# A change to a kernel

A Trainium2 kernel in raw Bass. Each change is traced through the code before it is run; then its result is given, and at the end why.

## The inputs

From the reference program:

~~~python
kernel_name = 'mk_xattn_ffn_d2_seqx_r8_8f30dc'
~~~

The reference program's inputs, by name, type and shape:

~~~text
x: float32 [8, 128, 512]
ctx_4096: float32 [8, 128, 512]
mask_Bx1x4096_ff1: float32 [8, 1, 512]
mask_1x1xSxS2_ff0: float32 [1, 1, 128, 128]
L0_xattn_Wq: float32 [64, 128]
L0_xattn_bq: float32 [64]
L0_xattn_Wk: float32 [64, 128]
L0_xattn_bk: float32 [64]
L0_xattn_Wv: float32 [64, 128]
L0_xattn_bv: float32 [64]
L0_xattn_Wo: float32 [128, 64]
L0_xattn_bo: float32 [128]
L0_ffn_w_gate: float32 [1376, 512]
L0_ffn_w_up: float32 [1376, 512]
L0_ffn_w_down: float32 [512, 1376]
L1_xattn_Wq: float32 [4096, 512]
L1_xattn_Wk: float32 [1024, 512]
L1_xattn_Wv: float32 [1024, 512]
L1_xattn_Wo: float32 [512, 4096]
L1_xattn_q_norm_w: float32 [128]
L1_xattn_k_norm_w: float32 [128]
L1_ffn_w12: float32 [1024, 512]
L1_ffn_b12: float32 [1024]
L1_ffn_w3: float32 [512, 512]
L1_ffn_b3: float32 [512]
~~~

## The kernel

This version passes the check below. Parts that the changes do not touch are left out, as marked.

~~~python
from contextlib import ExitStack
import concourse.bass as bass
from concourse import mybir
F32 = mybir.dt.float32
FR = mybir.dt.float32r
ACT = mybir.ActivationFunctionType
ALU = mybir.AluOpType
AX_X = mybir.AxisListType.X
P = 128
NB = 8
D = 512
KC = D // P
TOK = NB * P
HALF = TOK // 2
EPS = 1e-5
# ... lines 16 to 20 left out
KVH, GROUP, HD = 8, 4, 128
INTER = 1376
CH0 = (INTER + P - 1) // P
CH1 = D // P
def wait(eng, sem, value):
    if isinstance(value, int) and value <= 0:
        return
    eng.wait_ge(sem, value)
def build(nc, A, out):
    with ExitStack() as ctx:
# ... lines 31 to 34 left out
        ps = ctx.enter_context(nc.psum_tensor("ps", [P, 8, 512], F32))
# ... lines 36 to 38 left out
        ident = g_("ident", [P, P])
        ones_col = g_("ones_col", [P, 1])
        neghalf = g_("neghalf", [P, NB * 4])
        stats = g_("stats", [P, NB, 6])
        meanvar = g_("meanvar", [P, NB, 2])
        vareps = g_("vareps", [P, NB])
        rstd = g_("rstd", [P, NB])
        kT_dram = nc.dram_tensor("kT_scratch", (KVH, HD, TOK), F32, kind="Internal").ap()
        v_dram = nc.dram_tensor("v_scratch", (KVH, P, NB, HD), F32, kind="Internal").ap()
        with ExitStack() as l0:
# ... lines 49 to 93 left out
            gel_hi = a_("gel_hi", [E0, 2, 512], FR)
            gel_lo = a_("gel_lo", [E0, 2, 512], FR)
            delta0 = work0[:, 0].rearrange("p a s n -> p a (s n)")[:, 0:2]
        rest = ctx.enter_context(ExitStack())
# ... lines 98 to 114 stand in the diff
        pT_hi = r_("pT_hi", [P, 2, GROUP * P], FR)
        pT_lo = r_("pT_lo", [P, 2, GROUP * P], FR)
        mask1 = r_("mask1", [P, P])
        qvar = r_("qvar", [P, 4, GROUP])
        rq = r_("rq", [P, 2, 4, GROUP])
        negmax = r_("negmax", [P, NB, GROUP])
        psum1 = r_("psum1", [P, NB, GROUP])
        rden1 = r_("rden1", [P, NB, GROUP])
        b12 = r_("b12", [P, 2, CH1])
# ... lines 124 to 138 stand in the diff
            gT_lo = t_("gT_lo", [P, 2, 512], FR)
        names = """const_in x_in kvw_in0 kvw_in1 ctxT_in ctx_in mask_in maskb_ready maskb_in0 maskb_in1 kT_written v_written
            const_ready ident_zero ident_ready col_ready wst_hi_ready wst_lo_ready kvw_hi_ready kvw_lo_ready
            factor_ready stat_step l0_rstd_ready xn_ready xh_ready xl_ready th_ready tl_ready vaug_ready
            k_done k_copied ksum_ready krstd_step knorm_ready stack_done neghi_ready stack_ready v0_done
            v0_ready v_done v_copied kT_done kT_copied
# ... lines 145 to 154 stand in the diff
        FF = [{n: sem(f"ffn{i}_{n}") for n in (
# ... lines 156 to 161 stand in the diff
        def _(sp):
            for dst, src in ((wst_stage[:], A["wst"]), (stack_col[:, 0:6], A["stack_col"]), (wv0[:], A["wv0"]),
# ... lines 164 to 167 left out
            sp.dma_start(x[:], A["x"].rearrange("b p s -> p b s")).then_inc(S["x_in"], 16)
# ... lines 169 to 174 left out
            for c in range(2):
                sp.dma_start(ffn_stage[:, c], A["ffn0"][c]).then_inc(FF[0][f"w_in{c}"], 16)
            def l0_step(b, last=False):
                if not last:
                    sp.wait_ge(S["th_ready"], b + 1)
                    sp.wait_ge(S["tl_ready"], b + 1)
                    sp.dma_start(ctxT_stage[:], A["ctxT"][:, :, bass.ds((b + 1) * P, P)]).then_inc(S["ctxT_in"], 16)
# ... lines 182 to 200 left out
            def ffn_load(i, c, slot):
                sp.wait_ge(FF[i]["wlo_ready"], c - 1)
                sp.dma_start(ffn_stage[:, slot], A[f"ffn{i}"][bass.ds(c, 1)].rearrange("a p n -> p (a n)"))\
                  .then_inc(FF[i][f"w_in{slot}"], 16)
            ffn_load(0, 2, 0)
            sp.wait_ge(S["x0_ready"], NB)
            sp.dma_start(mask1[:], A["mask1"]).then_inc(S["att_const_in"], 16)
            sp.dma_start(b12[:], A["b12"]).then_inc(S["att_const_in"], 16)
            sp.dma_start(b3[:], A["b3"].partition_broadcast(P)).then_inc(S["att_const_in"], 16)
            sp.wait_ge(S["kT_written"], 16 * NB)
            sp.wait_ge(S["v_written"], 16 * NB)
            def att_load(g):
# ... lines 213 to 220 stand in the diff
                sp.dma_start(wo_stage[:], A["wo"][bass.ds(g, 1)].rearrange("a p h n -> p (a h) n"))\
                  .then_inc(S["wo_in"], 16)
            att_load(0)
            with sp.Fori(3, CH0 - 1, 2) as c:
                ffn_load(0, c, 1)
                ffn_load(0, c + 1, 0)
            with sp.Fori(1, KVH) as g:
                att_load(g)
            sp.wait_ge(FF[0]["wlo_ready"], CH0)
            for c in range(2):
                sp.dma_start(ffn_stage[:, c], A["ffn1"][c]).then_inc(FF[1][f"w_in{c}"], 16)
# ... lines 232 to 238 stand in the diff
        def _(pool):
            V = nc.gpsimd
            V.memset(ident[:], 0.0).then_inc(S["ident_zero"], 1)
            V.memset(neghalf[:], -0.5).then_inc(S["const_ready"], 1)
# ... lines 243 to 248 left out
            V.tensor_tensor(wst_lo[:], wst_stage[:], wst_hi[:].bitcast(F32), ALU.subtract).then_inc(S["wst_lo_ready"], 1)
            pool.wait_ge(S["const_ready"], 2)
            pool.wait_ge(S["stat_step"], 17)
            V.tensor_tensor(rstd[:], vareps[:], neghalf[:, 0:NB], ALU.pow).then_inc(S["l0_rstd_ready"], 1)
            def lows(b):
# ... lines 254 to 257 left out
                V.tensor_tensor(xn0_lo[:], xn0[:], xn0_hi[:].bitcast(F32), ALU.subtract).then_inc(S["xl_ready"], 1)
            lows(0)
            pool.wait_ge(S["kvw_hi_ready"], 1)
            V.tensor_tensor(wkv_lo[:, 0], kv_stage, wkv_hi[:, 0].bitcast(F32), ALU.subtract).then_inc(S["kvw_lo_ready"], 1)
            pool.wait_ge(S["kvw_hi_ready"], 2)
            V.tensor_tensor(wkv_lo[:, 1], kv_stage, wkv_hi[:, 1].bitcast(F32), ALU.subtract).then_inc(S["kvw_lo_ready"], 1)
            def l0_step(b, last=False):
                pool.wait_ge(S["krstd_step"], 2 * b + 1)
                V.tensor_tensor(krstd[:], kvar[:], neghalf[:, 0:KVH], ALU.pow).then_inc(S["krstd_step"], 1)
                pool.wait_ge(S["krstd_step"], 2 * b + 2)
                wait(pool, S["kT_done"], 2 * b)
                V.tensor_tensor(k_norm[:], k_raw[:], krstd[:].unsqueeze(2).broadcast_to([P, KVH, HD]), ALU.mult)\
                 .then_inc(S["knorm_ready"], 1)
                if not last:
                    lows(b + 1)
            l0_step(0)
# ... lines 274 to 289 stand in the diff
                        ffn_low(i, c + 1, 1)
                    ffn_low(i, n - 1, 0)
# ... lines 292 to 298 stand in the diff
                V.tensor_tensor(lo[:], stage[:], hi[:].bitcast(F32), ALU.subtract).then_inc(S[f"{name}_lo_ready"], 1)
            def q_rstd(g, half):
                pool.wait_ge(S["qvar_ready"], 2 * g + half + 1)
                V.tensor_tensor(rq[:, half], qvar[:], neghalf[:].rearrange("p (a b) -> p a b", b=GROUP)[:, 0:4],
                                ALU.pow).then_inc(S["rq_ready"], 1)
            def normalise(g, b):
                pool.wait_ge(S["rden_ready"], NB * g + b + 1)
                V.tensor_tensor(prob[:, b % 4], prob[:, b % 4],
# ... lines 307 to 313 stand in the diff
                    normalise(g, b)
                low("wo", wo_lo, wo_stage, wo_hi, g)
                q_rstd(g, 1)
                if not last:
                    low("wq", wq_lo, wq_stage, wq_hi, g + 1)
# ... lines 319 to 329 stand in the diff
            def copy(o, i):
                return nc.scalar.activation(o, i, ACT.Copy)
            act.wait_ge(S["const_in"], 16 * 8)
            copy(wst_hi[:], wst_stage[:]).then_inc(S["wst_hi_ready"], 1)
            copy(mask_sel[:], mask_sel_s[:]).then_inc(S["wst_hi_ready"], 1)
            copy(wo0_hi[:], wo0_stage[:]).then_inc(S["wo0_split"], 1)
            act.wait_ge(S["ctxT_in"], 16)
            copy(ctxT_hi[:], ctxT_stage[:]).then_inc(S["th_ready"], 1)
            act.wait_ge(S["xn_ready"], 1)
            copy(xn0_hi[:], xn0[:]).then_inc(S["xh_ready"], 1)
            act.wait_ge(S["kvw_in0"], 16)
            copy(wkv_hi[:, 0], kv_stage).then_inc(S["kvw_hi_ready"], 1)
            act.wait_ge(S["kvw_in1"], 16)
            copy(wkv_hi[:, 1], kv_stage).then_inc(S["kvw_hi_ready"], 1)
            act.wait_ge(S["col_ready"], 1)
            act.wait_ge(S["factor_ready"], 1)
            def evac_t0(pair, r):
                act.wait_ge(S["t0_done"], 4 * pair + r + 1)
                wait(act, S["pv0_done"], pair)
                copy(pT0[:, r], ps[:, 4 + r % 2].rearrange("p (s n) -> p s n", s=4)).then_inc(S["t0_by_act"], 1)
# ... lines 350 to 353 left out
            def l0_step(b, first=False, last=False):
# ... lines 355 to 382 left out
                if not last:
                    act.wait_ge(S["ctxT_in"], 16 * (b + 2))
                    copy(ctxT_hi[:], ctxT_stage[:]).then_inc(S["th_ready"], 1)
                    act.wait_ge(S["xn_ready"], b + 2)
                    copy(xn0_hi[:], xn0[:]).then_inc(S["xh_ready"], 1)
# ... lines 388 to 396 left out
            for b in range(NB):
# ... lines 398 to 400 left out
                nc.scalar.activation(gel[:, b % 2], ps[0:E0, b % 2], ACT.Gelu).then_inc(S["gelu_ready"], 1)
                act.wait_ge(S["gelu_ready"], b + 1)
# ... lines 403 to 412 stand in the diff
                wait(act, FF[i]["down_done"], NB * (c - 1))
                copy(ffn_hi[:, slot], ffn_stage[:, slot]).then_inc(FF[i]["whi_ready"], 1)
            def ffn_act(i, c, slot, prefetch):
                for half in range(2):
                    act.wait_ge(FF[i]["gu_done"], 2 * c + half + 1)
                    wait(act, FF[i]["gated_ready"], 2 * c + half - 1)
                    bias = b12[:, 0, c:c + 1] if i == 1 else 0.0
                    nc.scalar.activation(silu[:, half], ps[:, half], ACT.Silu, bias=bias)\
                      .then_inc(FF[i]["silu_ready"], 1)
                    act.wait_ge(FF[i]["gated_ready"], 2 * c + half + 1)
                    wait(act, FF[i]["down_done"], NB * (c - 1) + 4 + 4 * half)
# ... lines 424 to 456 stand in the diff
                    e = nc.scalar.activation(prob[:, b % 4, h], prob[:, b % 4, h], ACT.Exp,
                                             bias=negmax[:, b, h:h + 1], accum_out=psum1[:, b, h:h + 1])
                e.then_inc(S["exp_ready"], 1)
            def p_part(g, b):
# ... lines 461 to 514 stand in the diff
            V = nc.vector
# ... lines 516 to 518 left out
            V.tensor_tensor(stack_col[:, 6:10].rearrange("p (a b) -> p a b", b=2),
# ... lines 520 to 536 stand in the diff
                                meanvar[:, bass.ds(b, 1), 0:1].rearrange("p a s -> p (a s)"),
                                rstd[:, bass.ds(b, 1)], ALU.subtract, ALU.mult).then_inc(S["xn_ready"], 1)
# ... lines 539 to 542 left out
                wait(dve, S["stack_done"], 4 * b)
                V.tensor_scalar(mask_bias[:], mask_step[:], MASKED, None, ALU.add).then_inc(S["maskb_ready"], 1)
# ... lines 545 to 548 left out
            V.tensor_tensor(wo0_lo[:], wo0_stage[:], wo0_hi[:].bitcast(F32), ALU.subtract).then_inc(S["wo0_split"], 1)
            dve.wait_ge(S["kvw_lo_ready"], 2)
            def evac_t0(pair, r):
                dve.wait_ge(S["t0_done"], 4 * pair + r + 1)
                wait(dve, S["pv0_done"], pair)
# ... lines 554 to 608 left out
            def add0(b):
                dve.wait_ge(S["wo0_done"], b + 1)
                dve.wait_ge(S[f"maskb_in{b % 2}"], 16 * (b // 2 + 1))
                V.scalar_tensor_tensor(delta0[:, b % 2], ps[:, 2 + b % 2], bo0[:], mask_b[:, b % 2],
                                       ALU.add, ALU.mult).then_inc(S["delta0_ready"], 1)
                dve.wait_ge(S["delta0_ready"], b + 1)
                V.tensor_tensor(x[:, b], x[:, b], delta0[:, b % 2], ALU.add).then_inc(S["x0_ready"], 1)
            gel_low(0)
            for b in range(NB):
# ... lines 618 to 637 stand in the diff
                dve.wait_ge(FF[i]["silu_ready"], 2 * c + half + 1)
                bias = b12[:, 1, c:c + 1] if i == 1 else 0.0
                wait(dve, FF[i]["glo_ready"], 2 * c + half - 1)
                V.scalar_tensor_tensor(gated[:, half], ps[:, 2 + half], bias, silu[:, half], ALU.add, ALU.mult)\
                 .then_inc(FF[i]["gated_ready"], 1)
# ... lines 643 to 674 stand in the diff
                V.tensor_scalar(qvar[:], ps[:, 7, 0:16].rearrange("p (b h) -> p b h", b=4), 1.0 / HD, EPS,
                                ALU.mult, ALU.add).then_inc(S["qvar_ready"], 1)
            def soft(g, b):
                n = 8 * g + b
                dve.wait_ge(S["s_done"], n + 1)
                dve.wait_ge(S["rq_ready"], 2 * g + b // 4 + 1)
                wait(dve, S["t_done"], n - 3)
# ... lines 682 to 688 left out
            def denominators(g, b):
                n = 8 * g + b
                dve.wait_ge(S["exp_ready"], n + 1)
                V.reciprocal(rden1[:, b], psum1[:, b]).then_inc(S["rden_ready"], 1)
# ... lines 693 to 699 stand in the diff
                dve.wait_ge(S["ohi_ready"], n + 1)
                V.tensor_tensor(oT_lo[:, b % 4], ps[:, 5].rearrange("p (h n) -> p h n", h=GROUP),
                                oT_hi[:, b % 4].bitcast(F32), ALU.subtract).then_inc(S["olo_ready"], 1)
            def x_add(g, t):
                n = 8 * g + t
                dve.wait_ge(S["wo_done"], n + 1)
# ... lines 706 to 757 stand in the diff
            def three(o, w_hi, w_lo, m_hi, m_lo, start, stop):
                T.matmul(o, w_hi, m_hi, start=start, stop=False)
                T.matmul(o, w_hi, m_lo, start=False, stop=False)
                return T.matmul(o, w_lo, m_hi, start=False, stop=stop)
            def project(o, w, bank, done):
# ... lines 763 to 765 left out
                last.then_inc(S[done], 1)
            def scores(pair, q):
                wait(pe, S["sub0_ready"], pair)
# ... lines 769 to 776 left out
            def spread(pair, q, bank):
# ... lines 778 to 784 left out
                def times_v(r):
                    pe.wait_ge(S[("t0_by_act", "t0_by_dve")[r % 2]], 2 * pair + r // 2 + 1)
                    for s in range(4):
                        head, patch = 4 * (s // 2) + r, s % 2
                        last = T.matmul(pv[:, patch, head], pT0[:, r, s], v_aug[:, 2 * q + patch, head],
                                        start=True, stop=True)
                    return last
# ... lines 792 to 863 left out
            for b in range(NB):
                if b + 1 < NB:
                    turn_o(b + 1)
                pe.wait_ge(S["gello_ready"], b + 1)
# ... lines 868 to 881 stand in the diff
                    for k in range(KC):
                        cols = slice(u * D + k * P, u * D + (k + 1) * P)
# ... lines 884 to 890 stand in the diff
                    wait(pe, FF[i]["x_added"], NB * c + t - 3)
                    toks = slice((t % 4) * P, (t % 4 + 1) * P)
# ... lines 893 to 916 stand in the diff
                if h == 0:
                    wait(pe, S["qvar_ready"], 2 * g + half)
                for b in range(4):
                    last = T.matmul(ps[:, 7, 4 * b + h:4 * b + h + 1], q_sq[:, h, b * P:(b + 1) * P], ones_col[:],
                                    start=True, stop=True)
                last.then_inc(S["ss_done"], 1)
# ... lines 923 to 943 stand in the diff
                if b == 0:
                    pe.wait_ge(S["v_lo_ready"], g + 1)
                pe.wait_ge(S["ptlo_ready"], n + 1)
                wait(pe, S["olo_ready"], n)
                three(ps[:, 5], v_hi[:, b], v_lo[:, b], pT_hi[:, b % 2], pT_lo[:, b % 2], True, True)\
                    .then_inc(S["pv_done"], 1)
            def output(g, t, after_output=False):
                n = 8 * g + t
                if t == 0:
# ... lines 953 to 959 stand in the diff
                    last = three(ps[:, t % 2], oT_hi[:, t % 4, h], oT_lo[:, t % 4, h], wo_hi[:, h], wo_lo[:, h],
                                 h == 0, h == GROUP - 1)
                last.then_inc(S["wo_done"], 1)
# ... lines 963 to 981 stand in the diff
                    if j >= 1:
                        square_sums(g, 1, j - 1)
# ... lines 984 to 1024 stand in the diff
    import concourse.bacc as _bacc
    from concourse.bass_utils import run_bass_kernel_spmd as _run
    a = {k: np.asarray(v) for k, v in inputs.items()}
    def chunks(w, rows=P):
        return np.ascontiguousarray(w.T.reshape(-1, P, w.shape[0]).transpose(1, 0, 2))
# ... lines 1030 to 1049 left out
    def ffn(gate, up, down):
        n = -(-gate.shape[0] // P)
        o = np.zeros((n, P, 3 * D), np.float32)
        for u, w in enumerate((gate, up)):
            full = np.zeros((n * P, D), np.float32)
            full[:w.shape[0]] = w
            o[:, :, u * D:(u + 1) * D] = full.reshape(n, P, KC, P).transpose(0, 3, 2, 1).reshape(n, P, D)
        full = np.zeros((n * P, D), np.float32)
        full[:down.shape[1]] = down.T
        o[:, :, 2 * D:] = full.reshape(n, P, D)
        return o
# ... lines 1061 to 1095 left out
~~~

## The check

Each version is built for the chip and then run in the instruction-level simulator with its race detector on. The run must end, and the outputs must be finite and agree with the reference within bounds. A version can fail by a data race, a semaphore race, a deadlock, NaN or inf, wrong values, a read of memory that it has not written, or a refusal by the build. The simulator fills memory that was never written with NaN and refuses most reads of bytes that still belong to an earlier tile.

## Change 1, to the kernel above

~~~diff
--- before.py
+++ after.py
@@ -98,17 +98,15 @@
         r_ = alloc(rest)
         hT_hi = r_("hT_hi", [P, KC, TOK], FR)
         hT_lo = r_("hT_lo", [P, KC, TOK], FR)
-        xn = r_("xn", [P, 2, D])
+        xn = r_("xn", [P, 4, D])
         wq_stage = r_("wq_stage", [P, GROUP, KC, P])
         wo_stage = r_("wo_stage", [P, GROUP, D])
-        kT_stage = r_("kT_stage", [P, TOK])
+        kT = r_("kT", [P, TOK])
         v_stage = r_("v_stage", [P, NB, HD])
         wq_hi = r_("wq_hi", [P, GROUP, KC, P], FR)
         wq_lo = r_("wq_lo", [P, GROUP, KC, P], FR)
         wo_hi = r_("wo_hi", [P, GROUP, D], FR)
         wo_lo = r_("wo_lo", [P, GROUP, D], FR)
-        kT_hi = r_("kT_hi", [P, TOK], FR)
-        kT_lo = r_("kT_lo", [P, TOK], FR)
         v_hi = r_("v_hi", [P, NB, HD], FR)
         v_lo = r_("v_lo", [P, NB, HD], FR)
         prob = r_("prob", [P, 4, GROUP, P])
@@ -124,15 +122,14 @@
         b3 = r_("b3", [P, D])
         with ExitStack() as att:
             t_ = alloc(att)
-            qT_hi = t_("qT_hi", [P, GROUP, HALF], FR)
-            qT_lo = t_("qT_lo", [P, GROUP, HALF], FR)
+            qT = t_("qT", [P, GROUP, HALF])
             q_sq = t_("q_sq", [P, GROUP, HALF])
             oT_hi = t_("oT_hi", [P, 4, GROUP, P], FR)
             oT_lo = t_("oT_lo", [P, 4, GROUP, P], FR)
         with ExitStack() as ff:
             t_ = alloc(ff)
-            ffn_hi = t_("ffn_hi", [P, 2, 3 * D], FR)
-            ffn_lo = t_("ffn_lo", [P, 2, 3 * D], FR)
+            ffn_w = t_("ffn_w", [P, 2, 2, 3 * D], FR)
+            ffn_hi, ffn_lo = ffn_w[:, :, 0], ffn_w[:, :, 1]
             silu = t_("silu", [P, 2, 512])
             gated = t_("gated", [P, 2, 512])
             gT_hi = t_("gT_hi", [P, 2, 512], FR)
@@ -145,10 +142,10 @@
             s0_done max0_ready sub0_ready exp0_ready t0_done t0_by_act t0_by_dve pv0_done rden0_ready o0_ready
             oT0_done gelu_ready gelhi_ready gello_ready wo0_done delta0_ready x0_ready wo0_split
             wq_in wo_in kT_in v_in att_const_in out_written
-            wq_hi_ready wq_lo_ready wo_hi_ready wo_lo_ready kT_hi_ready kT_lo_ready v_hi_ready v_lo_ready
-            q_done sq_ready qhi_ready qlo_ready ss_done qvar_ready rq_step rq_ready
+            wq_hi_ready wq_lo_ready wo_hi_ready wo_lo_ready v_hi_ready v_lo_ready
+            q_done sq_ready q_copied ss_done qvar_ready rq_step rq_ready
             s_done masked_ready negmax_ready exp_ready rden_ready pn_ready
-            t_done pthi_ready ptlo_ready pv_done ohi_ready olo_ready wo_done x_added""".split()
+            t_done pthi_ready ptlo_ready pv_done ohi_ready olo_ready wo_done x_added result_ready""".split()
         S = {n: sem(n) for n in names}
         LN = [{n: sem(f"ln{i}_{n}") for n in ("step", "rstd_ready", "xn_ready", "t_done", "hi_ready", "lo_ready")}
               for i in range(3)]
@@ -156,6 +153,8 @@
             "w_in0", "w_in1", "whi_ready", "wlo_ready", "gu_done", "silu_ready", "gated_ready", "ghi_ready",
             "glo_ready", "down_done", "x_added")} for i in range(2)]
         A_BANK, B_BANK = 6, 7
+        T_BANKS = 4, 6
+        LN_BANKS = (((1, 3), (1, 3)), ((2, 3), (2, 3)), ((2, 3), (1, 3)))
         scores0 = ps[:, 0:4, :].rearrange("p a (s n) -> p a s n", s=4)
         block = ctx.enter_context(nc.Block())
         @block.sync
@@ -213,8 +212,8 @@
                 wait(sp, S["wq_lo_ready"], g)
                 sp.dma_start(wq_stage[:], A["wq"][bass.ds(g, 1)].rearrange("a p h k n -> p (a h) k n"))\
                   .then_inc(S["wq_in"], 16)
-                wait(sp, S["kT_lo_ready"], g)
-                sp.dma_start(kT_stage[:], kT_dram[bass.ds(g, 1)].rearrange("a p n -> p (a n)")).then_inc(S["kT_in"], 16)
+                wait(sp, S["s_done"], 8 * g)
+                sp.dma_start(kT[:], kT_dram[bass.ds(g, 1)].rearrange("a p n -> p (a n)")).then_inc(S["kT_in"], 16)
                 wait(sp, S["v_lo_ready"], g)
                 sp.dma_start(v_stage[:], v_dram[bass.ds(g, 1)].rearrange("a p b d -> p (a b) d")).then_inc(S["v_in"], 16)
                 wait(sp, S["wo_lo_ready"], g)
@@ -232,7 +231,7 @@
             for c in range(2, CH1):
                 ffn_load(1, c, c % 2)
             for t in range(NB):
-                sp.wait_ge(FF[1]["x_added"], NB * (CH1 - 1) + t + 1)
+                sp.wait_ge(S["result_ready"], t + 1)
                 sp.dma_start(out[t], x[:, t]).then_inc(S["out_written"], 16)
             sp.wait_ge(S["out_written"], 16 * NB)
         @block.gpsimd
@@ -274,16 +273,20 @@
             with pool.Fori(1, NB - 1) as b:
                 l0_step(b)
             l0_step(NB - 1, last=True)
-            def ln_rstd(i):
-                pool.wait_ge(LN[i]["step"], 17)
-                V.tensor_tensor(rstd[:], vareps[:], neghalf[:, 0:NB], ALU.pow).then_inc(LN[i]["rstd_ready"], 1)
+            def ln_rstd(i, half):
+                pool.wait_ge(LN[i]["step"], 9 * half + 9)
+                tiles = slice(4 * half, 4 * half + 4)
+                V.tensor_tensor(rstd[:, tiles], vareps[:, tiles], neghalf[:, tiles], ALU.pow)\
+                 .then_inc(LN[i]["rstd_ready"], 1)
             def ffn_low(i, c, slot):
                 pool.wait_ge(FF[i]["whi_ready"], c + 1)
                 V.tensor_tensor(ffn_lo[:, slot], ffn_stage[:, slot], ffn_hi[:, slot].bitcast(F32), ALU.subtract)\
                  .then_inc(FF[i]["wlo_ready"], 1)
             def ffn(i, n):
-                for c in range(2):
-                    ffn_low(i, c, c)
+                ln_rstd(2 * i, 0)
+                ffn_low(i, 0, 0)
+                ln_rstd(2 * i, 1)
+                ffn_low(i, 1, 1)
                 if n > 4:
                     with pool.Fori(2, n - 1, 2) as c:
                         ffn_low(i, c, 0)
@@ -292,7 +295,6 @@
                 else:
                     for c in range(2, n):
                         ffn_low(i, c, c % 2)
-            ln_rstd(0)
             ffn(0, CH0)
             def low(name, lo, stage, hi, g):
                 pool.wait_ge(S[f"{name}_hi_ready"], g + 1)
@@ -307,7 +309,6 @@
                                 rden1[:, b].unsqueeze(2).broadcast_to([P, GROUP, P]), ALU.mult)\
                  .then_inc(S["pn_ready"], 1)
             def att_step(g, last=False):
-                low("kT", kT_lo, kT_stage, kT_hi, g)
                 q_rstd(g, 0)
                 low("v", v_lo, v_stage, v_hi, g)
                 for b in range(4):
@@ -319,11 +320,11 @@
                 for b in range(4, 8):
                     normalise(g, b)
             low("wq", wq_lo, wq_stage, wq_hi, 0)
-            ln_rstd(1)
+            ln_rstd(1, 0)
+            ln_rstd(1, 1)
             with pool.Fori(0, KVH - 1) as g:
                 att_step(g)
             att_step(KVH - 1, last=True)
-            ln_rstd(2)
             ffn(1, CH1)
         @block.scalar
         def _(act):
@@ -403,10 +404,11 @@
                 if b >= 2:
                     act.wait_ge(S["wo0_done"], b - 1)
                 copy(gel_hi[:, b % 2], gel[:, b % 2]).then_inc(S["gelhi_ready"], 1)
-            def ln(i):
-                for t in range(NB):
+            def ln(i, tiles):
+                for t in tiles:
                     act.wait_ge(LN[i]["t_done"], t + 1)
-                    copy(hT_hi[:, :, t * P:(t + 1) * P], ps[:, t % 2].rearrange("p (k n) -> p k n", k=KC))\
+                    copy(hT_hi[:, :, t * P:(t + 1) * P],
+                         ps[:, LN_BANKS[i][t // 4][t % 2]].rearrange("p (k n) -> p k n", k=KC))\
                         .then_inc(LN[i]["hi_ready"], 1)
             def ffn_high(i, c, slot):
                 act.wait_ge(FF[i][f"w_in{slot}"], 8 * c + (8 if slot else 16))
@@ -424,33 +426,32 @@
                     copy(gT_hi[:, half], gated[:, half]).then_inc(FF[i]["ghi_ready"], 1)
                     if half == 0 and prefetch:
                         ffn_high(i, c + 1, 1 - slot)
+            def high(name, hi, stage, g):
+                act.wait_ge(S[f"{name}_in"], 16 * (g + 1))
+                copy(hi[:], stage[:]).then_inc(S[f"{name}_hi_ready"], 1)
             def ffn(i, n):
                 ffn_high(i, 0, 0)
+                ln(2 * i, range(NB))
                 ffn_act(i, 0, 0, True)
                 if n > 4:
                     with act.Fori(1, n - 2, 2) as c:
                         ffn_act(i, c, 1, True)
                         ffn_act(i, c + 1, 0, True)
                     ffn_act(i, n - 2, 1, True)
+                    high("wq", wq_hi, wq_stage, 0)
                     ffn_act(i, n - 1, 0, False)
                 else:
                     for c in range(1, n):
                         ffn_act(i, c, c % 2, c < n - 1)
             act.wait_ge(S["kT_written"], 16 * NB)
             act.wait_ge(S["v_written"], 16 * NB)
-            ln(0)
+            act.wait_ge(S["x0_ready"], NB)
             ffn(0, CH0)
-            def high(name, hi, stage, g):
-                act.wait_ge(S[f"{name}_in"], 16 * (g + 1))
-                copy(hi[:], stage[:]).then_inc(S[f"{name}_hi_ready"], 1)
             def q_out(g, half, h):
                 n = 8 * g + 4 * half + h
                 act.wait_ge(S["q_done"], n + 1)
                 wait(act, S["ss_done"], n - 3)
                 nc.scalar.activation(q_sq[:, h], ps[:, h % 2], ACT.Square).then_inc(S["sq_ready"], 1)
-                if h == 0:
-                    wait(act, S["s_done"], 8 * g + 4 * half)
-                copy(qT_hi[:, h], ps[:, h % 2]).then_inc(S["qhi_ready"], 1)
             def exps(g, b):
                 act.wait_ge(S["negmax_ready"], 8 * g + b + 1)
                 for h in range(GROUP):
@@ -461,54 +462,56 @@
                 n = 8 * g + b
                 act.wait_ge(S["t_done"], n + 1)
                 wait(act, S["pv_done"], n - 1)
-                copy(pT_hi[:, b % 2], ps[:, 4]).then_inc(S["pthi_ready"], 1)
+                copy(pT_hi[:, b % 2], ps[:, T_BANKS[b % 2]]).then_inc(S["pthi_ready"], 1)
             def o_high(g, b):
                 n = 8 * g + b
                 act.wait_ge(S["pv_done"], n + 1)
                 wait(act, S["wo_done"], n - 3)
                 copy(oT_hi[:, b % 4], ps[:, 5].rearrange("p (h n) -> p h n", h=GROUP)).then_inc(S["ohi_ready"], 1)
             def att_step(g, first=False, last=False):
-                if first:
-                    high("kT", kT_hi, kT_stage, g)
                 for j in range(4):
                     q_out(g, 0, j)
-                    if not first:
+                    if first:
+                        ln(1, [4 + j])
+                    else:
+                        if j == 0:
+                            exps(g - 1, 7)
                         p_part(g - 1, 4 + j)
-                        if j == 0:
-                            high("kT", kT_hi, kT_stage, g)
-                        else:
+                        if j >= 1:
                             o_high(g - 1, 3 + j)
                 if not first:
                     o_high(g - 1, 7)
                 high("v", v_hi, v_stage, g)
-                for j in range(4):
+                for j in range(3):
                     exps(g, j)
                 if not first:
                     act.wait_ge(S["wo_done"], 8 * g)
                 high("wo", wo_hi, wo_stage, g)
                 for j in range(4):
                     q_out(g, 1, j)
+                    if j == 0:
+                        exps(g, 3)
                     p_part(g, j)
                     if j >= 1:
                         o_high(g, j - 1)
-                o_high(g, 3)
                 if not last:
                     act.wait_ge(S["q_done"], 8 * g + 8)
                     high("wq", wq_hi, wq_stage, g + 1)
-                for j in range(4, 8):
+                o_high(g, 3)
+                for j in range(4, 7):
                     exps(g, j)
-            high("wq", wq_hi, wq_stage, 0)
-            ln(1)
+            ln(1, range(4))
             att_step(0, first=True)
             with act.Fori(1, KVH - 1) as g:
                 att_step(g)
             att_step(KVH - 1, last=True)
+            exps(KVH - 1, 7)
             for j in range(4):
                 p_part(KVH - 1, 4 + j)
                 if j >= 1:
                     o_high(KVH - 1, 3 + j)
             o_high(KVH - 1, 7)
-            ln(2)
+            act.wait_ge(S["s_done"], NB * KVH)
             ffn(1, CH1)
         @block.vector
         def _(dve):
@@ -520,17 +523,19 @@
                             stack_col[:, 0:4].rearrange("p (a b) -> p a b", b=2),
                             stack_col[:, 4:6].unsqueeze(1).broadcast_to([P, 2, 2]), ALU.mult)\
              .then_inc(S["col_ready"], 1)
-            def layer_stats(s, before):
-                for t in range(NB):
-                    before(t)
-                    V.bn_stats(stats[:, t], x[:, t]).then_inc(s, 1)
-                for t in range(NB):
-                    dve.wait_ge(s, t + 1)
-                    a = V.bn_aggr(meanvar[:, t], stats[:, t])
-                    a.then_inc(s, 1)
-                dve.wait_ge(s, 2 * NB)
-                V.tensor_scalar(vareps[:], meanvar[:, :, 1], EPS, None, ALU.add).then_inc(s, 1)
-            layer_stats(S["stat_step"], lambda t: dve.wait_ge(S["x_in"], 16) if t == 0 else None)
+            def tile_stats(s, t):
+                V.bn_stats(stats[:, t], x[:, t]).then_inc(s, 1)
+            def variances(s, tiles, done):
+                for n, t in enumerate(tiles):
+                    dve.wait_ge(s, done + n + 1)
+                    V.bn_aggr(meanvar[:, t], stats[:, t]).then_inc(s, 1)
+                dve.wait_ge(s, done + 2 * len(tiles))
+                V.tensor_scalar(vareps[:, tiles[0]:tiles[-1] + 1], meanvar[:, tiles[0]:tiles[-1] + 1, 1], EPS, None,
+                                ALU.add).then_inc(s, 1)
+            dve.wait_ge(S["x_in"], 16)
+            for t in range(NB):
+                tile_stats(S["stat_step"], t)
+            variances(S["stat_step"], range(NB), 0)
             def normal0(b):
                 wait(dve, S["xl_ready"], b)
                 V.tensor_scalar(xn0[:], x[:, bass.ds(b, 1)].rearrange("p a s -> p (a s)"),
@@ -618,20 +623,23 @@
                 if b + 1 < NB:
                     gel_low(b + 1)
                 add0(b)
-            def ln(i, before):
-                layer_stats(LN[i]["step"], before)
-                dve.wait_ge(LN[i]["rstd_ready"], 1)
-                def xn_tile(t):
-                    if t >= 2:
-                        dve.wait_ge(LN[i]["t_done"], t - 1)
-                    V.tensor_scalar(xn[:, t % 2], x[:, t], meanvar[:, t, 0:1], rstd[:, t:t + 1],
+            def ln_stat(i, t, sem_x, added):
+                dve.wait_ge(sem_x, added)
+                tile_stats(LN[i]["step"], t)
+            def ln_var(i, half):
+                variances(LN[i]["step"], range(4 * half, 4 * half + 4), 9 * half)
+            def ln_normal(i, half):
+                dve.wait_ge(LN[i]["rstd_ready"], half + 1)
+                for t in range(4 * half, 4 * half + 4):
+                    if half:
+                        dve.wait_ge(LN[i]["t_done"], t - 3)
+                    V.tensor_scalar(xn[:, t % 4], x[:, t], meanvar[:, t, 0:1], rstd[:, t:t + 1],
                                     ALU.subtract, ALU.mult).then_inc(LN[i]["xn_ready"], 1)
-                xn_tile(0)
-                for t in range(NB):
-                    if t + 1 < NB:
-                        xn_tile(t + 1)
+            def ln_low(i, half):
+                for t in range(4 * half, 4 * half + 4):
                     dve.wait_ge(LN[i]["hi_ready"], t + 1)
-                    V.tensor_tensor(hT_lo[:, :, t * P:(t + 1) * P], ps[:, t % 2].rearrange("p (k n) -> p k n", k=KC),
+                    V.tensor_tensor(hT_lo[:, :, t * P:(t + 1) * P],
+                                    ps[:, LN_BANKS[i][half][t % 2]].rearrange("p (k n) -> p k n", k=KC),
                                     hT_hi[:, :, t * P:(t + 1) * P].bitcast(F32), ALU.subtract)\
                      .then_inc(LN[i]["lo_ready"], 1)
             def ffn_gate(i, c, half):
@@ -643,32 +651,57 @@
                 dve.wait_ge(FF[i]["ghi_ready"], 2 * c + half + 1)
                 V.tensor_tensor(gT_lo[:, half], gated[:, half], gT_hi[:, half].bitcast(F32), ALU.subtract)\
                  .then_inc(FF[i]["glo_ready"], 1)
-            def ffn_add(i, c, half):
+            def ffn_add(i, c, half, after=lambda t: None):
                 for t in range(4 * half, 4 * half + 4):
                     dve.wait_ge(FF[i]["down_done"], NB * c + t + 1)
                     V.tensor_tensor(x[:, t], x[:, t], ps[:, 4 + t % 4], ALU.add).then_inc(FF[i]["x_added"], 1)
-            def ffn_step(i, c, first=False):
-                ffn_gate(i, c, 0)
-                if not first:
+                for t in range(4 * half, 4 * half + 4):
+                    after(t)
+            def ffn(i, n, ln_next=None):
+                ln_normal(2 * i, 1)
+                ln_low(2 * i, 1)
+                ffn_gate(i, 0, 0)
+                ffn_gate(i, 0, 1)
+                ffn_add(i, 0, 0)
+                def step(c):
+                    ffn_gate(i, c, 0)
                     ffn_add(i, c - 1, 1)
-                ffn_gate(i, c, 1)
-                ffn_add(i, c, 0)
-            def ffn(i, n):
-                ffn_step(i, 0, first=True)
+                    ffn_gate(i, c, 1)
+                    ffn_add(i, c, 0)
                 if n > 4:
-                    with dve.Fori(1, n) as c:
-                        ffn_step(i, c)
+                    with dve.Fori(1, n - 1) as c:
+                        step(c)
                 else:
-                    for c in range(1, n):
-                        ffn_step(i, c)
-                ffn_add(i, n - 1, 1)
-            ln(0, lambda t: dve.wait_ge(S["x0_ready"], t + 1))
-            ffn(0, CH0)
-            def q_low(g, half, h):
+                    for c in range(1, n - 1):
+                        step(c)
+                def stat(t):
+                    if ln_next is not None:
+                        ln_stat(ln_next, t, FF[i]["x_added"], NB * (n - 1) + t + 1)
+                ffn_gate(i, n - 1, 0)
+                ffn_add(i, n - 2, 1)
+                ffn_add(i, n - 1, 0, stat)
+                if ln_next is not None:
+                    ln_var(ln_next, 0)
+                ffn_gate(i, n - 1, 1)
+                if ln_next is not None:
+                    ln_normal(ln_next, 0)
+                ffn_add(i, n - 1, 1, stat)
+                if ln_next is not None:
+                    ln_var(ln_next, 1)
+                    ln_low(ln_next, 0)
+            for half in range(2):
+                for t in range(4 * half, 4 * half + 4):
+                    ln_stat(0, t, S["x0_ready"], t + 1)
+                ln_var(0, half)
+            ln_normal(0, 0)
+            ln_low(0, 0)
+            ffn(0, CH0, ln_next=1)
+            def q_copy(g, half, h):
                 n = 8 * g + 4 * half + h
-                dve.wait_ge(S["qhi_ready"], n + 1)
-                V.tensor_tensor(qT_lo[:, h], ps[:, h % 2], qT_hi[:, h].bitcast(F32), ALU.subtract)\
-                 .then_inc(S["qlo_ready"], 1)
+                dve.wait_ge(S["sq_ready"], n + 1)
+                if h == 0:
+                    wait(dve, S["s_done"], 8 * g + 4 * half)
+                V.tensor_copy(qT[:, h], ps[:, h % 2]).then_inc(S["q_copied"], 1)
             def q_var(g, half):
                 dve.wait_ge(S["ss_done"], 8 * g + 4 * half + 4)
                 wait(dve, S["rq_ready"], 2 * g + half)
@@ -693,7 +726,7 @@
             def p_part(g, b):
                 n = 8 * g + b
                 dve.wait_ge(S["pthi_ready"], n + 1)
-                V.tensor_tensor(pT_lo[:, b % 2], ps[:, 4], pT_hi[:, b % 2].bitcast(F32), ALU.subtract)\
+                V.tensor_tensor(pT_lo[:, b % 2], ps[:, T_BANKS[b % 2]], pT_hi[:, b % 2].bitcast(F32), ALU.subtract)\
                  .then_inc(S["ptlo_ready"], 1)
             def o_low(g, b):
                 n = 8 * g + b
@@ -706,52 +739,71 @@
                 V.tensor_tensor(x[:, t], x[:, t], ps[:, t % 2], ALU.add).then_inc(S["x_added"], 1)
             def att_step(g, first=False):
                 for j in range(4):
-                    q_low(g, 0, j)
-                    if not first:
+                    q_copy(g, 0, j)
+                    if first:
+                        ln_one(4 + j)
+                    else:
+                        if j == 0:
+                            denominators(g - 1, 7)
                         p_part(g - 1, 4 + j)
                         if j >= 1:
                             o_low(g - 1, 3 + j)
-                if not first:
-                    o_low(g - 1, 7)
                 for j in range(4):
                     if not first:
                         x_add(g - 1, 4 + j)
+                        if j == 0:
+                            o_low(g - 1, 7)
                     if j == 0:
                         q_var(g, 0)
                     soft(g, j)
                     if j >= 1:
                         denominators(g, j - 1)
-                denominators(g, 3)
                 for j in range(4):
-                    q_low(g, 1, j)
+                    q_copy(g, 1, j)
+                    if j == 0:
+                        denominators(g, 3)
                     p_part(g, j)
                     if j >= 1:
                         o_low(g, j - 1)
-                o_low(g, 3)
                 for j in range(4):
                     x_add(g, j)
                     if j == 0:
+                        o_low(g, 3)
                         q_var(g, 1)
                     soft(g, 4 + j)
                     if j >= 1:
                         denominators(g, 4 + j - 1)
-                denominators(g, 7)
-            ln(1, lambda t: dve.wait_ge(FF[0]["x_added"], NB * (CH0 - 1) + t + 1))
+            def ln_one(t):
+                dve.wait_ge(LN[1]["hi_ready"], t + 1)
+                V.tensor_tensor(hT_lo[:, :, t * P:(t + 1) * P],
+                                ps[:, LN_BANKS[1][1][t % 2]].rearrange("p (k n) -> p k n", k=KC),
+                                hT_hi[:, :, t * P:(t + 1) * P].bitcast(F32), ALU.subtract)\
+                 .then_inc(LN[1]["lo_ready"], 1)
+            ln_normal(1, 1)
             dve.wait_ge(S["att_const_in"], 48)
             att_step(0, first=True)
             with dve.Fori(1, KVH) as g:
                 att_step(g)
+            denominators(KVH - 1, 7)
             for j in range(4):
                 p_part(KVH - 1, 4 + j)
                 if j >= 1:
                     o_low(KVH - 1, 3 + j)
+                ln_stat(2, j, S["x_added"], NB * (KVH - 1) + j + 1)
+            ln_var(2, 0)
             o_low(KVH - 1, 7)
+            x_add(KVH - 1, 4)
+            ln_normal(2, 0)
+            for j in range(1, 4):
+                x_add(KVH - 1, 4 + j)
             for j in range(4):
-                x_add(KVH - 1, 4 + j)
-            ln(2, lambda t: dve.wait_ge(S["x_added"], NB * (KVH - 1) + t + 1))
-            V.tensor_tensor(x[:], x[:], b3[:].unsqueeze(1).broadcast_to([P, NB, D]), ALU.add).then_inc(S["stat_step"], 1)
-            dve.wait_ge(S["stat_step"], 18)
+                ln_stat(2, 4 + j, S["x_added"], NB * (KVH - 1) + 5 + j)
+            ln_var(2, 1)
+            ln_low(2, 0)
             ffn(1, CH1)
+            for t in range(NB):
+                dve.wait_ge(FF[1]["x_added"], NB * (CH1 - 1) + t + 1)
+                V.tensor_tensor(x[:, t], x[:, t], b3[:], ALU.add).then_inc(S["result_ready"], 1)
         @block.tensor
         def _(pe):
             T = nc.tensor
@@ -868,14 +920,14 @@
                 wait(pe, S["delta0_ready"], b - 1)
                 three(ps[:, 2 + b % 2], wo0_hi[:], wo0_lo[:], gel_hi[:, b % 2], gel_lo[:, b % 2], True, True)\
                     .then_inc(S["wo0_done"], 1)
-            def ln(i):
-                for t in range(NB):
-                    pe.wait_ge(LN[i]["xn_ready"], t + 1)
-                    wait(pe, LN[i]["lo_ready"], t - 1)
-                    for k in range(KC):
-                        last = T.transpose(ps[:, t % 2, k * P:(k + 1) * P], xn[:, t % 2, k * P:(k + 1) * P], ident[:])
-                    last.then_inc(LN[i]["t_done"], 1)
-            def gate_up(i, c, slot, half):
+            def ln_turn(i, t):
+                pe.wait_ge(LN[i]["xn_ready"], t + 1)
+                wait(pe, LN[i]["lo_ready"], t - 1)
+                bank = LN_BANKS[i][t // 4][t % 2]
+                for k in range(KC):
+                    last = T.transpose(ps[:, bank, k * P:(k + 1) * P], xn[:, t % 4, k * P:(k + 1) * P], ident[:])
+                last.then_inc(LN[i]["t_done"], 1)
+            def gate_up(i, c, slot, half, between=lambda u: None):
                 pe.wait_ge(FF[i]["wlo_ready"], c + 1)
                 wait(pe, FF[i]["gated_ready"], 2 * c + half - 1)
                 for u, bank in ((0, half), (1, 2 + half)):
@@ -884,7 +936,9 @@
                         toks = slice(half * HALF, (half + 1) * HALF)
                         last = three(ps[:, bank], ffn_hi[:, slot, cols], ffn_lo[:, slot, cols],
                                      hT_hi[:, k, toks], hT_lo[:, k, toks], k == 0, k == KC - 1)
-                last.then_inc(FF[i]["gu_done"], 1)
+                    if u == 1:
+                        last.then_inc(FF[i]["gu_done"], 1)
+                    between(u)
             def down(i, c, slot, half):
                 pe.wait_ge(FF[i]["glo_ready"], 2 * c + half + 1)
                 for t in range(4 * half, 4 * half + 4):
@@ -893,24 +947,36 @@
                     three(ps[:, 4 + t % 4], gT_hi[:, half, toks], gT_lo[:, half, toks],
                           ffn_hi[:, slot, 2 * D:], ffn_lo[:, slot, 2 * D:], True, True)\
                         .then_inc(FF[i]["down_done"], 1)
-            def ffn_step(i, c, slot, first=False):
-                gate_up(i, c, slot, 0)
-                if not first:
+            def ffn(i, n):
+                for t in range(4):
+                    ln_turn(2 * i, t)
+                pe.wait_ge(LN[2 * i]["lo_ready"], 4)
+                def turn_two(u):
+                    ln_turn(2 * i, 4 + 2 * u)
+                    ln_turn(2 * i, 5 + 2 * u)
+                gate_up(i, 0, 0, 0, turn_two)
+                pe.wait_ge(LN[2 * i]["lo_ready"], NB)
+                gate_up(i, 0, 0, 1)
+                down(i, 0, 0, 0)
+                def step(c, slot):
+                    gate_up(i, c, slot, 0)
                     down(i, c - 1, 1 - slot, 1)
-                gate_up(i, c, slot, 1)
-                down(i, c, slot, 0)
-            def ffn(i, n):
-                pe.wait_ge(LN[i * 2]["lo_ready"], NB)
-                ffn_step(i, 0, 0, first=True)
+                    gate_up(i, c, slot, 1)
+                    down(i, c, slot, 0)
                 if n > 4:
-                    with pe.Fori(1, n, 2) as c:
-                        ffn_step(i, c, 1)
-                        ffn_step(i, c + 1, 0)
+                    with pe.Fori(1, n - 2, 2) as c:
+                        step(c, 1)
+                        step(c + 1, 0)
+                    step(n - 2, 1)
                 else:
-                    for c in range(1, n):
-                        ffn_step(i, c, c % 2)
-                down(i, n - 1, (n - 1) % 2, 1)
-            ln(0)
+                    for c in range(1, n - 1):
+                        step(c, c % 2)
+                slot = (n - 1) % 2
+                gate_up(i, n - 1, slot, 0)
+                down(i, n - 2, 1 - slot, 1)
+                down(i, n - 1, slot, 0)
+                gate_up(i, n - 1, slot, 1)
+                down(i, n - 1, slot, 1)
             ffn(0, CH0)
             def square_sums(g, half, h):
                 pe.wait_ge(S["sq_ready"], 8 * g + 4 * half + h + 1)
@@ -923,21 +989,20 @@
             def score(g, b):
                 n = 8 * g + b
                 if b == 0:
-                    pe.wait_ge(S["kT_lo_ready"], g + 1)
+                    pe.wait_ge(S["kT_in"], 16 * (g + 1))
                 if b % 4 == 0:
-                    pe.wait_ge(S["qlo_ready"], n + 4)
+                    pe.wait_ge(S["q_copied"], n + 4)
                 wait(pe, S["masked_ready"], n - 1)
                 for h in range(GROUP):
                     q, k = slice((b % 4) * P, (b % 4 + 1) * P), slice(b * P, (b + 1) * P)
-                    last = three(ps[:, 2 + b % 2, h * P:(h + 1) * P], qT_hi[:, h, q], qT_lo[:, h, q],
-                                 kT_hi[:, k], kT_lo[:, k], True, True)
+                    last = T.matmul(ps[:, 2 + b % 2, h * P:(h + 1) * P], qT[:, h, q], kT[:, k], start=True, stop=True)
                 last.then_inc(S["s_done"], 1)
             def turn_p(g, b):
                 n = 8 * g + b
                 pe.wait_ge(S["pn_ready"], n + 1)
-                wait(pe, S["ptlo_ready"], n)
+                wait(pe, S["ptlo_ready"], n - 1)
                 for h in range(GROUP):
-                    last = T.transpose(ps[:, 4, h * P:(h + 1) * P], prob[:, b % 4, h], ident[:])
+                    last = T.transpose(ps[:, T_BANKS[b % 2], h * P:(h + 1) * P], prob[:, b % 4, h], ident[:])
                 last.then_inc(S["t_done"], 1)
             def times_v(g, b):
                 n = 8 * g + b
@@ -953,7 +1018,7 @@
                     pe.wait_ge(S["wo_lo_ready"], g + 1)
                 pe.wait_ge(S["olo_ready"], n + 1)
                 if t % 4 < 2 and not after_output:
-                    pe.wait_ge(S["qlo_ready"], 8 * g + (7 if t < 4 else 11) + t % 4)
+                    pe.wait_ge(S["q_copied"], 8 * g + (7 if t < 4 else 11) + t % 4)
                 else:
                     pe.wait_ge(S["x_added"], n - 1)
                 for h in range(GROUP):
@@ -963,19 +1028,23 @@
             def att_step(g, first=False):
                 for j in range(4):
                     queries_after(g, 0, j, first)
+                    if first:
+                        ln_turn(1, 4 + j)
                     if j >= 1:
                         square_sums(g, 0, j - 1)
                     if not first:
                         turn_p(g - 1, 4 + j)
                         if j >= 1:
                             times_v(g - 1, 3 + j)
-                if not first:
-                    times_v(g - 1, 7)
                 for j in range(4):
                     if not first:
                         output(g - 1, 4 + j)
+                        if j == 0:
+                            times_v(g - 1, 7)
                     if j == 0:
                         square_sums(g, 0, 3)
+                        if first:
+                            pe.wait_ge(LN[1]["lo_ready"], NB)
                     score(g, j)
                 for j in range(4):
                     queries_after(g, 1, j, first)
@@ -984,41 +1053,40 @@
                     turn_p(g, j)
                     if j >= 1:
                         times_v(g, j - 1)
-                times_v(g, 3)
                 for j in range(4):
                     output(g, j)
                     if j == 0:
+                        times_v(g, 3)
                         square_sums(g, 1, 3)
                     score(g, 4 + j)
             def queries_after(g, half, h, first):
                 n = 8 * g + 4 * half + h
                 pe.wait_ge(S["wq_lo_ready"], g + 1)
                 if h >= 2:
-                    pe.wait_ge(S["qlo_ready"], n - 1)
+                    pe.wait_ge(S["q_copied"], n - 1)
                 elif half == 0 and not first:
                     pe.wait_ge(S["x_added"], 8 * g - 5 + h)
                 elif half == 1 and not first:
                     pe.wait_ge(S["x_added"], 8 * g - 1 + h)
                 elif half == 1:
-                    pe.wait_ge(S["qlo_ready"], 3 + h)
+                    pe.wait_ge(S["q_copied"], 3 + h)
                 for k in range(KC):
                     toks = slice(half * HALF, (half + 1) * HALF)
                     last = three(ps[:, h % 2], wq_hi[:, h, k], wq_lo[:, h, k], hT_hi[:, k, toks], hT_lo[:, k, toks],
                                  k == 0, k == KC - 1)
                 last.then_inc(S["q_done"], 1)
-            ln(1)
-            pe.wait_ge(LN[1]["lo_ready"], NB)
+            for t in range(4):
+                ln_turn(1, t)
+            pe.wait_ge(LN[1]["lo_ready"], 4)
             att_step(0, first=True)
             with pe.Fori(1, KVH) as g:
                 att_step(g)
+            turn_p(KVH - 1, 4)
             for j in range(4):
-                turn_p(KVH - 1, 4 + j)
-                if j >= 1:
-                    times_v(KVH - 1, 3 + j)
-            times_v(KVH - 1, 7)
-            for j in range(4):
+                if j < 3:
+                    turn_p(KVH - 1, 5 + j)
+                times_v(KVH - 1, 4 + j)
                 output(KVH - 1, 4 + j, after_output=True)
-            ln(2)
             ffn(1, CH1)
 def kernel(**inputs):
     import numpy as np
~~~

### Trace

1. Hunks in order.
- `xn` grows from 2 to 4 slots, `kT` replaces `kT_stage`, and `kT_hi/kT_lo` go: +4096 − 8192 bytes a partition.
- `qT` replaces `qT_hi/qT_lo`. `ffn_w` holds hi and lo side by side.
- Semaphores: `q_copied` and `result_ready` added, `qhi/qlo` and `kT_hi/lo` removed. `T_BANKS` 4, 6 and `LN_BANKS` added.
- SP: the kT load waits on `s_done`, and the output waits on `result_ready`.
- Pool: `ln_rstd` by halves, kT `low` removed.
- ACT: `ln(i, tiles)`, `high("wq")` inside `ffn`, `exps(g,7)` and `exps(g,3)` moved, `o_high(g,3)` moved, a wait on `s_done` 64.
- DVE: statistics by halves, LN interleaved with the FFN tail, `q_copy`, moved `o_low` and `denominators`, a new attention tail, b3 added at the end.
- PE: `ln_turn`, a new FFN tail, single fp32 scores, `times_v` moved after an output, a new attention tail.

2. Are the att and ff overlays still ordered? In bytes, `qT` is 0–8192, `q_sq` –16384, `oT_hi` –24576, `oT_lo` –32768. FFN slot 0 is 0–12288, slot 1 –24576, `silu` –28672, `gated` –32768. On entry to attention, `q_sq` and `qT` are written after `q_done`, which follows all FFN matmuls; the Trainium skill's TensorE page says matmuls complete in program order. On the way out, slot 0 waits for `act.wait_ge(S["s_done"], NB * KVH)`, and slot 1 and `silu` come after `gu_done` 1, behind the last outputs. The overlays hold.

3. Do the half-wise LN counts agree? Half 0 makes 4 `bn_stats`, 4 `bn_aggr` and 1 variance add: 9. Half 1 reaches 18. Pool waits for `9 * half + 9`, so 9 and 18. `variances` for half 1 starts from `done` = 9: waits 10 to 13, then 17, then increments to 18. These agree. `rstd` for LN1 is written only after DVE has passed its LN0 reads.

4. LN0 banks: tiles alternate banks 1 and 3. `gate_up(0,0,0,0)` writes banks 0 and 2, with tiles 4 and 5 turned between and tiles 6 and 7 after. `gate_up(0,0,0,1)` takes 1 and 3 after `lo_ready` 8. Slots `xn[t % 4]` are reused after `t_done` t − 3. Whether the larger `xn` falls on layer-0 bytes still read by a transfer rests on lines 49 to 93, which are left out.

5. FFN0 tail, n = 11. The DVE loop does c = 1..9 and the tail 10. PE and ACT do 1..8 in pairs, then 9, then 10 in slot 0. PE issues gate(10,0), down(9,1), down(10,0), gate(10,1), down(10,1). DVE issues gate(10,0), add(9,1), add(10,0), gate(10,1), `ln_normal(1,0)`, add(10,1). `ln_normal(1,0)` needs `rstd_ready` 1, which Pool gives after `low("wq")`; `high("wq")` stands before ACT's `ffn_act(10)`, so nothing closes a ring. For n = 4, the tail is chunk 3 in slot 1.

6. First attention trip: PE does q0, turn 4, q1, turn 5, sq0, q2 (`q_copied` 1), turn 6 (`lo_ready` 5). ACT does Square 0, ln 4, Square 1, ln 5. DVE does copy 0, low 4, copy 1, low 5. Scores into banks 2 and 3 follow `LN[1]["lo_ready"]` 8. DVE reads a q bank only after `sq_ready`, so ACT and DVE do not meet in one bank.

7. `turn_p` alternates banks 4 and 6 with `wait(pe, S["ptlo_ready"], n - 1)`: tile n − 2, the previous user of that bank, has been read. `pT_hi[b % 2]` waits for `pv_done` n − 1.

8. Middle trip, g = 3. PE: queries(3,0,0..3) with turns (2,4..7) and `times_v` (2,4..6), then output(2,4), `times_v(2,7)`, score(3,0). output(2,4) waits for `q_copied` 16+11 = 27 and `olo_ready` 21; DVE gives both in its first loop. DVE then does `x_add(2,4)` before `o_low(2,7)`. `times_v(2,7)` follows output(2,4) only, which needs nothing from `x_add(2,4)`. Then output(2,6) waits for `x_added` 21, given by that `x_add`. This ring is open.
   The second half: output(3,0) waits for `q_copied` 31; `x_add(3,0)` precedes `o_low(3,3)`; `times_v(3,3)` precedes output(3,1). Also open.

9. Does the peeled tail keep that order? With KVH − 1 = 7, `x_added` stands at 7·8 + 4 = 60 after `att_step(7)`, through `x_add(7,3)`.
   PE tail: turn 4; then for each j: turn 5+j, `times_v(KVH - 1, 4 + j)`, `output(KVH - 1, 4 + j, after_output=True)`. The flag sends every output to `pe.wait_ge(S["x_added"], n - 1)`.
   - j = 0: n = 60 waits for 59; met. It needs `olo_ready` 61, which `o_low(7,4)` in DVE's j = 1 gives after turn 5, already issued.
   - j = 1: n = 61 waits for 60; met.
   - j = 2: turn 7, `times_v(7,6)`, then output(7,6), n = 62, waits for `x_added` 61. That is `x_add(7,4)`.
   - j = 3 would issue `times_v(7,7)`, behind output(7,6) on PE.

10. Where does DVE issue `x_add(7,4)`? Its tail loop does `p_part` 4..7, `o_low` 4..6 and `ln_stat(2,0..3)`, the last needing `x_added` 60. Then `ln_var(2, 0)`, then `o_low(KVH - 1, 7)`, and only then `x_add(KVH - 1, 4)`.
   `o_low(7,7)` has `dve.wait_ge(S["ohi_ready"], n + 1)`, n = 63: 64. ACT gives the 64th in `o_high(7,7)`, after `pv_done` ≥ 64. `pv_done` 64 comes from `times_v(7,7)`.
   The ring: PE at output(7,6) waits for `x_add(7,4)`; DVE at `o_low(7,7)` waits for ACT; ACT waits for `times_v(7,7)`; that is queued behind output(7,6).

11. Can another increment lift `x_added` to 61? `S["x_added"]` is incremented only in `x_add`; `FF[i]["x_added"]` is a separate semaphore. The removed PE tail ran `times_v(7,7)` before every tail output, which left this DVE order free; the merged loop takes that away. The ring stands on every schedule.

12. Remaining places, briefly. Scores take fp32 `qT` and `kT` after `kT_in` and `q_copied`; `kT` is reloaded after `s_done` 8g. The b3 add waits for `x_added` 24 + t + 1, and the transfer out for `result_ready` t + 1.

13. Weighing. The printed overlays, LN counts and bank handovers close; the one open point is `xn` over unseen layer-0 bytes. The ring in steps 9 and 10 depends on no timing. Forecast: the run stops in the attention tail for head 7, with `x_added` at 60 and PE waiting for 61.

Verdict before the run: it deadlocks (chance of passing: 3 in 100).

### Result

The version deadlocked.

~~~text
DeadlockException: Deadlock detected!
simulate(): machine quiescent with 46 timeline(s) still parked — deadlock:
  core 0 I-1220: parked on SemWait { wait: SyncWait { sync_type: semaphore, id: 189, ant_name: Some("pv_done"), wait_mode: sem_ge_imm, wait_value: Some(64), wait_reg: None }, receive_overhead_ns: 4 }
  core 0 I-202: parked on SemWait { wait: SyncWait { sync_type: semaphore, id: 227, ant_name: Some("ffn1_wlo_ready"), wait_mode: sem_ge_imm, wait_value: Some(1), wait_reg: None }, receive_overhead_ns: 0 }
  core 0 I-2226: parked on SemWait { wait: SyncWait { sync_type: semaphore, id: 190, ant_name: Some("ohi_ready"), wait_mode: sem_ge_imm, wait_value: Some(64), wait_reg: None }, receive_overhead_ns: 7 }
[cut]
~~~

## Trying a fix

Steps 9 and 10 found it: `pv_done` 64 is ACT's wait in `o_high(7,7)`, `ohi_ready` 64 DVE's in `o_low(7,7)`; `ffn1_wlo_ready` 1 is SP downstream; the rest is cut. The repair must issue `x_add(7,4)` before `o_low(7,7)`, as `att_step` does, keeping PE's merged tail.

~~~diff
--- before.py
+++ after.py
@@ -792,6 +792,6 @@
                 ln_stat(2, j, S["x_added"], NB * (KVH - 1) + j + 1)
             ln_var(2, 0)
+            x_add(KVH - 1, 4)
             o_low(KVH - 1, 7)
-            x_add(KVH - 1, 4)
             ln_normal(2, 0)
             for j in range(1, 4):
~~~

`x_add(7,4)` needs `wo_done` 61, from output(7,4), already issued. It lifts `x_added` to 61, so output(7,6) and `times_v(7,7)` run and `pv_done` reaches 64. Output(7,7) then needs 62 from `x_add(7,5)`, behind `ln_normal(2,0)`, whose `rstd` Pool supplies at step 9. No count or space changes. The remaining risk is a fault in LN2 or FFN1, which this run never reached; their printed waits and banks close. Chance of passing: 88 in 100.

The patched version passed the check.

The run confirms that the swapped order ends and gives right values in the simulator; the patched version was not run on a chip. The patch cures the ring and keeps the merged tail; it only puts `o_low(7,7)` behind `x_add(7,4)`. The forecast's "which this run never reached" is false of LN2: DVE was parked in `o_low(7,7)`, after `ln_stat(2, j, ...)` and `ln_var(2, 0)`. It is false in part of FFN1 too: SP was parked in `ffn_load(1, 2, 0)`, after it had issued FFN1's first two loads.

## Why change 1 failed

The deciding rule is that an engine issues in order, so waits that form a circle across engines never end. The circle is read from the code; the message prints two of its three waits, ACT's and DVE's. Before the change DVE also had `o_low` before `x_add(KVH - 1, 4)`, but PE issued `times_v(KVH - 1, 7)` ahead of every tail output. A chip would hang too (not run): the waits are real semaphores, and the Trainium skill's page "Debugging Trainium Hangs" names unsatisfiable waits as a cause.

The trace in hindsight. Steps 9 and 10 decided it, and their numbers agree with the code; the printed message confirms the two counts of 64, and PE's wait for `x_added` 61 is not among its printed lines. Step 4 left `xn` over layer-0 bytes to unseen lines. The patched version keeps the four-slot `xn` and passed, so the simulator's check accepts that placement; for a chip this was not run. The passing run showed no second fault behind the ring.

To carry over. When a change moves a producer behind a wait on its engine, as the merged tail does here, trace the increments that the wait needs and check that none of them is issued behind a wait that needs the moved producer, directly or through another engine.
